# Retention, channel-mixing feed-forward and relative-bias attention layer over eight sequences

A Trainium2 kernel in Tile, and a series of changes to it. Each change is traced through the code, then its result is given.

For each of eight sequences the kernel runs a retention block, a channel-mixing feed-forward, a 16-head attention with relative bias and a second feed-forward, each with its residual. The retention, feed-forward and projection stages are Python generators ("lanes") that `step` interleaves on an estimated clock, while `all_maxima` finds the row maxima of each head pair and `all_weighed` forms exponentials and weighted values for groups of two pairs. TensorE writes seven PSUM banks lent through `lend` and an eighth, `acc`. ScalarE and VectorE read the results from PSUM, GpSimd works on SBUF tiles, and stacks of q, k and v pass through DRAM tiles. TensorE keeps the order in which the generators emit its instructions; Tile places the semaphores and hands out tile slots.

## The inputs

The reference program's inputs, by name, type and shape:

~~~text
L0_attn_a_x: float32 [8, 1024, 256]
L0_attn_a_ln_w: float32 [256]
L0_attn_a_ln_b: float32 [256]
L0_attn_a_Wq: float32 [256, 256]
L0_attn_a_Wk: float32 [256, 256]
L0_attn_a_Wv: float32 [256, 512]
L0_attn_a_Wg: float32 [256, 512]
L0_attn_a_g_norm_w: float32 [128]
L0_attn_a_Wo: float32 [512, 256]
L0_attn_b_wq: float32 [256, 256]
L0_attn_b_bq: float32 [256]
L0_attn_b_wk: float32 [256, 256]
L0_attn_b_bk: float32 [256]
L0_attn_b_wv: float32 [256, 256]
L0_attn_b_bv: float32 [256]
L0_attn_b_wo: float32 [256, 256]
L0_attn_b_bo: float32 [256]
L0_attn_b_rel_bias: float32 [32, 16]
L0_ffn_W_r: float32 [256, 256]
L0_ffn_W_k: float32 [256, 256]
L0_ffn_W_v: float32 [256, 256]
L0_ffn_mu_r: float32 [256]
L0_ffn_mu_k: float32 [256]
~~~

## The kernel

This version passes the check below.

~~~python
from contextlib import ExitStack
import numpy as np
import concourse.bass as bass
import concourse.tile as tile
from concourse import mybir
from concourse._compat import with_exitstack
F32 = mybir.dt.float32
F32R = mybir.dt.float32r
BF16 = mybir.dt.bfloat16
AF = mybir.ActivationFunctionType
ALU = mybir.AluOpType
AX = mybir.AxisListType
PSUM = bass.MemoryType.PSUM
DRAM = bass.MemoryType.DRAM
P = 128
B, T, D = 8, 1024, 256
NT = T // P
ND = D // P
HALF = 512
EPS = 1e-5
RH, RDK, RDV = 4, 64, 128
AH, AHD = 16, 16
NG = 4
NPAIR = AH // 2
NBUCK, MAXDIST = 32, 128
Q_PARTS, K_PARTS = (0, 0, 1), (0, 1, 0)
NPART = 2
HROWS = 64
N_STEP = NT - 2
NC, CT = 4, 2 * P
VW = AHD + 1
NJ = 5
NE = 5
LEAD = 40
OTHERS = 1330.0
START = 20.0
SHARE = 1.08
LATER = 1
RETAIN = 1.2
ROW_SHIFT = 3 * AHD
ROW_STEP = ROW_SHIFT + 2
NSTAT = HROWS - ROW_SHIFT
assert ROW_STEP + NPART * N_STEP <= HROWS
NU = 3 * P - 1
HOLD = {
    "s": 2.2, "p": 2.4, "qps": 3.6, "vps": 3.2, "gps": 3.4, "gtp": 1.6, "wps": 1.8, "tps": 2.2,
    "aps": 2.0, "ops": 4.2, "sps": 1.4, "ntp": 2.6, "ftp": 1.6, "kps": 2.0, "rps": 2.0, "yps": 2.1,
    "btp": 2.3, "qkp": 3.0, "bvp": 2.6, "obt": 1.6, "bop": 2.0, "otp": 1.8, "mxp": 1.2,
    "ups": 1.5, "bps": 1.5,
}
_C = {}
_at = 0
for _name, _n in (
    ("ident", P), ("cos", NT * 32), ("sin", NT * 32), ("dec", 2 * RH), ("gc", RH // 2),
):
    _C[_name] = (_at, _at + _n)
    _at += _n
NCONST = _at
def constants():
    f = np.float32
    c = np.zeros((P, NCONST), f)
    def put(name, a):
        c[:, _C[name][0] : _C[name][1]] = a.reshape(P, -1)
    put("ident", np.eye(P, dtype=f))
    i = np.arange(P)
    inv = f(1.0) / f(10000.0) ** (np.arange(0, RDK, 2, dtype=f) / f(RDK))
    freqs = (np.arange(T, dtype=f)[:, None] * inv[None, :]).astype(f).astype(np.float64)
    tok = lambda a: a.astype(f).reshape(NT, P, 32).transpose(1, 0, 2)
    put("cos", tok(np.cos(freqs)))
    put("sin", tok(np.sin(freqs)))
    gamma = 1.0 - 2.0 ** (-5.0 - np.arange(RH))
    dec = np.concatenate(
        [gamma[None, :] ** (-(i[:, None] + 1.0)), EPS * RDK * gamma[None, :] ** (-2 * (i[:, None] + 1.0))],
        axis=1,
    )
    put("dec", dec.astype(f))
    gc = np.zeros((P, RH // 2), f)
    for pr in range(RH // 2):
        gc[:RDK, pr] = gamma[2 * pr] ** P
        gc[RDK:, pr] = gamma[2 * pr + 1] ** P
    put("gc", gc)
    stat = np.zeros((2, NSTAT, T), f)
    blk = np.arange(T) // P
    stat[1, 0:2] = 1.0
    for s in range(N_STEP):
        for part in range(NPART):
            r = 2 + NPART * s + part
            stat[0, r] = (blk >= s + 2)[::-1]
            stat[1, r] = blk == s
    far = np.zeros((NSTAT, NPART + 1), f)
    far[0:2, NPART] = 1.0
    for s in range(N_STEP):
        for part in range(NPART):
            far[2 + NPART * s + part, part] = 1.0
    n = (NU - 1 - np.arange(NU)) - (P - 1)
    half = NBUCK // 2
    large = half + (
        np.log(np.maximum(n, 1).astype(f) / f(half)) / f(np.log(MAXDIST / half)) * f(NBUCK - half)
    ).astype(np.int32)
    bucket = np.maximum(np.where(n < half, n, np.minimum(large, NBUCK - 1)), 0)
    assert (bucket[n >= P] == NBUCK - 1).all()
    hot = np.zeros((NBUCK, NU), f)
    hot[bucket, np.arange(NU)] += 1.0
    hot[0] -= 1.0
    return {"c_main": c, "c_stat": stat, "c_far": far, "c_hot": hot}
def laid_out(inp):
    a = {k: np.asarray(v) for k, v in inp.items()}
    out = {"x": a["L0_attn_a_x"]}
    for k in ("Wq", "Wk", "Wv", "Wg", "Wo"):
        out["a_" + k] = a["L0_attn_a_" + k]
    chan = lambda v: v.reshape(ND, P).T
    out["a_ln"] = np.stack([chan(a["L0_attn_a_ln_w"]), chan(a["L0_attn_a_ln_b"])], axis=1)
    out["a_gn"] = a["L0_attn_a_g_norm_w"].reshape(P, 1)
    for k in ("W_r", "W_k", "W_v"):
        out["f_" + k] = a["L0_ffn_" + k].T
    out["f_mu"] = np.stack([chan(a["L0_ffn_mu_r"]), chan(a["L0_ffn_mu_k"])], axis=1)
    for k in ("wq", "wk", "wv", "wo"):
        out["b_" + k] = a["L0_attn_b_" + k].T
    out["b_bqk"] = np.stack([chan(a["L0_attn_b_bq"]), chan(a["L0_attn_b_bk"])], axis=1)
    out["b_bv"] = chan(a["L0_attn_b_bv"])
    out["b_bo"] = a["L0_attn_b_bo"].reshape(1, D)
    out["b_rel"] = a["L0_attn_b_rel_bias"]
    out.update(constants())
    return {k: np.ascontiguousarray(v) for k, v in out.items()}
@with_exitstack
def layer_kernel(ctx: ExitStack, tc: tile.TileContext, ap: dict, out: bass.AP):
    nc = tc.nc
    x = ap["x"]
    nc.scalar.add_instruction(
        mybir.InstLoadActFuncSet(
            name=nc.get_next_instruction_name(), act_func_set_id=0, ins=[], outs=[],
            engine=mybir.EngineType.Activation,
        )
    )
    cpool = ctx.enter_context(tc.tile_pool(name="const", bufs=1))
    work = ctx.enter_context(tc.tile_pool(name="work", bufs=2))
    psum = ctx.enter_context(tc.tile_pool(name="psum", bufs=2, space=PSUM))
    dram = ctx.enter_context(tc.tile_pool(name="dram", bufs=1, space=DRAM))
    def const(shape, name, dt=F32):
        return cpool.tile(shape, dt, tag=name, name=name)
    def tile2k(tag, bufs=1, dt=F32):
        return work.tile([P, HALF], dt, tag=tag, name=tag, bufs=bufs)
    banks = psum.tile([P, 7, HALF], F32, tag="banks", name="banks", bufs=1)
    until = [0.0] * 7
    clock = [0.0]
    def lend(name, n):
        best = None
        for b in range(7) if n == 1 else (0, 2, 4):
            at = max(clock[0], *until[b : b + n]) if n == 2 else max(clock[0], until[b])
            mate = 0.0 if n == 2 or b == 6 else max(0.0, 0.5 - 0.1 * max(0.0, until[b ^ 1] - at))
            if best is None or (at + mate, at) < best[:2]:
                best = (at + mate, at, b)
        _, at, b = best
        clock[0] = at
        until[b : b + n] = [at + HOLD[name]] * n
        return b
    def room(n):
        if n == 1:
            return min(until)
        return min(max(until[b], until[b + 1]) for b in (0, 2, 4))
    def misc(name):
        return banks[:, lend(name, 1), :]
    def pair(name):
        b = lend(name, 2)
        return banks[:, b : b + 2, :]
    def mm(o, lhsT, rhs, start=True, stop=True, share=1.0):
        nc.tensor.matmul(o, lhsT, rhs, start=start, stop=stop)
        n = 1
        for d in rhs.shape[1:]:
            n *= d
        clock[0] += share * (0.005 + (4 if rhs.dtype == F32 else 1) * max(n, 64) / 2400.0)
    def mm3(o, lhsT, rhs, first, last):
        for n, (i, j) in enumerate(((1, 0), (0, 1), (0, 0))):
            mm(o, lhsT[i], rhs[j], first and n == 0, last and n == 2)
    def turn(o, i):
        nc.tensor.transpose(o, i, ident)
        clock[0] += 0.11
    cm = const([P, NCONST], "cm")
    nc.scalar.dma_start(cm, ap["c_main"])
    def part(name):
        return cm[:, _C[name][0] : _C[name][1]]
    ident = part("ident")
    cos = part("cos").rearrange("p (n d) -> p n d", n=NT)
    sin = part("sin").rearrange("p (n d) -> p n d", n=NT)
    dec, gc = part("dec"), part("gc")
    ln = const([P, 2, ND], "ln")
    nc.scalar.dma_start(ln, ap["a_ln"])
    halves = lambda shape, name: [const(shape, f"{name}{i}", F32R) for i in range(2)]
    wqk, wv_a, wg_a = (halves([P, ND, 2 * D], n) for n in ("wqk", "wv_a", "wg_a"))
    def split(w, names):
        for c in range(ND):
            t = tile2k(f"xo{c % 2}", 2)
            for s, k in enumerate(names):
                n = 2 * D // len(names)
                nc.scalar.dma_start(t[:, s * n : (s + 1) * n], ap[k][c * P : (c + 1) * P])
            nc.scalar.copy(w[0][:, c], t)
            nc.vector.tensor_tensor(w[1][:, c], t, w[0][:, c], ALU.subtract)
    split(wqk, ("a_Wq", "a_Wk"))
    wo_a = const([P, RH, D], "wo_a")
    gn = const([P, 1], "gn")
    qblks = [const([P, RH // 2, 2, P], f"qblk{i}") for i in range(2)]
    for t in qblks:
        nc.gpsimd.memset(t, 0.0)
    mhalf = const([P, NT], "mhalf")
    nc.vector.memset(mhalf, -0.5)
    pms = [const([P, NT, 2, 4], f"pm{i}") for i in range(2)]
    for t in pms:
        nc.vector.memset(t, -3.0e38)
    vst = [const([P, 2, AH, VW], f"vst{i}") for i in range(1)]
    for t in vst:
        nc.gpsimd.memset(t[:, :, :, AHD:VW], 1.0)
    acc = psum.tile([P, HALF], F32, tag="acc", name="acc", bufs=1)
    nc.vector.memset(acc, 0.0)
    stk = [dram.tile([2, HROWS // AHD, AH, AHD, T], F32, name=f"stk{i}", tag=f"stk{i}") for i in range(2)]
    vd = [dram.tile([NG, NT, P, 4 * VW], F32, name=f"vd{i}", tag=f"vd{i}") for i in range(2)]
    xd = [dram.tile([T, D], F32, name=f"xd{i}", tag=f"xd{i}") for i in range(B)]
    od = [dram.tile([NT, P, D], F32, name=f"od{i}", tag=f"od{i}") for i in range(B)]
    ud = dram.tile([AH, NU], F32, name="ud", tag="ud")
    def small(shape, name, bufs=2, dt=F32):
        return work.tile(shape, dt, tag=name, name=name, bufs=bufs)
    mu = const([P, 2, ND], "mu")
    wf = {k: const([P, ND, D], k) for k in ("W_r", "W_k", "W_v")}
    wb = {k: halves([P, ND, D], "b" + k) for k in ("wq", "wk", "wv")}
    wo_b = const([P, ND, D], "wo_b")
    bqk = const([P, 2, ND], "bqk")
    bo = const([2, D], "bo", F32R)
    ones = const([2, P], "ones", F32R)
    def next_ones():
        split(wv_a, ("a_Wv",))
        split(wg_a, ("a_Wg",))
        nc.scalar.dma_start(wo_a, ap["a_Wo"].rearrange("(h p) n -> p h n", p=P))
        nc.scalar.dma_start(gn, ap["a_gn"])
    def scale_out():
        nc.vector.tensor_scalar(wo_a, wo_a, gn, 0.5, ALU.mult, ALU.mult)
    def later():
        while ("q", 0, LATER) not in done:
            yield None
        nc.sync.dma_start(mu, ap["f_mu"])
        for k, t in wf.items():
            nc.sync.dma_start(t, ap["f_" + k].rearrange("(c p) n -> p c n", p=P))
        nc.vector.tensor_scalar(wf["W_v"], wf["W_v"], 0.5, None, ALU.mult)
        for k, w in wb.items():
            t = tile2k("xo0", 2).rearrange("p (c n) -> p c n", c=ND)
            nc.sync.dma_start(t, ap["b_" + k].rearrange("(c p) n -> p c n", p=P))
            by = AHD**-0.5 if k == "wq" else 1.0
            nc.scalar.activation(w[0], t, AF.Copy, scale=by)
            nc.vector.scalar_tensor_tensor(w[1], t, by, w[0], ALU.mult, ALU.subtract)
        nc.sync.dma_start(wo_b, ap["b_wo"].rearrange("(c p) n -> p c n", p=P))
        nc.sync.dma_start(bqk, ap["b_bqk"])
        nc.vector.tensor_scalar(bqk[:, 0, :], bqk[:, 0, :], AHD**-0.5, None, ALU.mult)
        yield 3.0
        rel = small([NBUCK, AH], "rel", 1)
        nc.sync.dma_start(rel, ap["b_rel"])
        hot = tile2k("xo1", 2)
        nc.sync.dma_start(hot[:NBUCK, :NU], ap["c_hot"])
        ups = misc("ups")
        mm(ups[:AH, :NU], rel, hot[:NBUCK, :NU])
        usb = tile2k("xo1", 2)
        nc.vector.tensor_copy(usb[:AH, :NU], ups[:AH, :NU])
        nc.sync.dma_start(ud, usb[:AH, :NU])
        yield 3.0
        bv, bo1 = small([P, ND], "bv", 1), tile2k("ob0")[0:1, :D]
        nc.sync.dma_start(bv, ap["b_bv"])
        nc.sync.dma_start(bo1, ap["b_bo"])
        bps = misc("bps")
        for c in range(ND):
            mm(bps[0:1, :D], bv[:, c : c + 1], wo_b[:, c], c == 0, c == ND - 1)
        nc.vector.tensor_tensor(bo1, bo1, bps[0:1, :D], ALU.add)
        bos = [tile2k("xo1", 2, F32R)[0:1, :D] for _ in range(2)]
        one = tile2k("ob1")[0:2, :P]
        nc.vector.memset(one, 1.0)
        nc.vector.tensor_copy(ones, one)
        nc.vector.tensor_copy(bos[0], bo1)
        nc.vector.tensor_tensor(bos[1], bo1, bos[0], ALU.subtract)
        both = tile2k("xo0", 2)[0:2, :D]
        for i in range(2):
            nc.sync.dma_start(both[i : i + 1], bos[i].bitcast(F32))
        nc.vector.tensor_copy(bo, both)
        yield 1.0
        c_stat = ap["c_stat"]
        for i in range(2):
            nc.sync.dma_start(
                stk[0][i, ROW_SHIFT // AHD],
                bass.AP(tensor=c_stat.tensor, offset=c_stat.offset, ap=[[0, AH], [T, AHD], [1, T]]),
            )
        stat = work.tile([P, T], F32, tag="k", name="stat", bufs=NJ)
        nc.sync.dma_start(stat[:NSTAT], c_stat[1])
        far = small([NSTAT, NPART + 1], "far", 1)
        nc.sync.dma_start(far, ap["c_far"])
        d31, d0 = small([NSTAT, AH], "d31", 1), small([NSTAT, AH], "d0", 1)
        nc.sync.dma_start(d31, ap["b_rel"][NBUCK - 1].partition_broadcast(NSTAT))
        nc.sync.dma_start(d0, ap["b_rel"][0].partition_broadcast(NSTAT))
        nc.vector.tensor_tensor(d31, d31, d0, ALU.subtract)
        fac = small([NSTAT, AH], "fac", 1)
        nc.vector.tensor_scalar(fac, d31, 0.0, far[:, NPART : NPART + 1], ALU.mult, ALU.add)
        for part in range(NPART):
            db = small([NSTAT, AH], f"db{part}", 1, F32R)
            nc.vector.tensor_copy(db, d31)
            nc.vector.tensor_tensor(d31, d31, db.bitcast(F32), ALU.subtract)
            nc.vector.scalar_tensor_tensor(
                fac, db.bitcast(F32), far[:, part : part + 1], fac, ALU.mult, ALU.add
            )
        for h in range(AH):
            kr = work.tile([P, T], F32, tag="k", name="kr", bufs=NJ)[:NSTAT]
            nc.vector.tensor_scalar(kr, stat[:NSTAT], fac[:, h : h + 1], None, ALU.mult)
            for i in range(2):
                nc.sync.dma_start(stk[1][i, ROW_SHIFT // AHD, h], kr)
            if h % 4 == 3:
                yield 0.0
    def swift(alone):
        return nc.vector if alone else nc.gpsimd
    def power(a, n, name):
        y = small([P, n], name + "_y", 4)
        nc.gpsimd.tensor_tensor(y, a, mhalf[:, :n], ALU.pow)
        t = small([P, n], name + "_t", 1)
        nc.gpsimd.tensor_tensor(t, y, y, ALU.mult)
        nc.gpsimd.tensor_tensor(t, t, a, ALU.mult)
        nc.gpsimd.tensor_scalar(t, t, -0.5, 1.5, ALU.mult, ALU.add)
        nc.gpsimd.tensor_tensor(y, y, t, ALU.mult)
        return y
    def rstd(var, n, scale, eps, name):
        a = small([P, n], name + "_a", 1)
        nc.gpsimd.tensor_scalar(a, var, scale, eps, ALU.mult, ALU.add)
        return power(a, n, name)
    def moments(xc, name):
        st = small([P, 2, 6], name + "_st", 1)
        mv = small([P, 2, 2], name + "_mv", 4)
        for n in range(2):
            nc.vector.bn_stats(st[:, n, :], xc[:, n, :])
            nc.vector.bn_aggr(mv[:, n, :], st[:, n, :])
        less = mv[:, :, 0]
        nc.gpsimd.tensor_scalar(less, less, -1.0, 0.0, ALU.mult, ALU.add)
        return mv
    def stats(xc, name):
        mv = moments(xc, name)
        return mv, rstd(mv[:, :, 1], 2, 1.0, EPS, name)
    def turned(src, ps):
        p4 = ps.rearrange("p (c n t) -> p c n t", c=ND, n=2)
        for i in range(2):
            for c in range(ND):
                turn(p4[:, c, i, :], src[:, i, c * P : (c + 1) * P])
        return ps.rearrange("p (c t) -> p c t", c=ND)
    def product(a, b, name):
        m = small([P, 2], name, 4)
        nc.gpsimd.tensor_tensor(m, a, b, ALU.mult)
        return m
    def normed(xc, mv, rs, name):
        z = small([P, 2, D], "z", 2)
        nb = product(mv[:, :, 0], rs, name + "_nb")
        for n in range(2):
            nc.scalar.activation(
                z[:, n], xc[:, n], AF.Identity, scale=rs[:, n : n + 1], bias=nb[:, n : n + 1]
            )
        return z
    def rows_in(ap2, c):
        return ap2[c * CT : (c + 1) * CT, :].rearrange("(n p) d -> p n d", p=P)
    xc = {}
    def retention(b):
        norms = {}
        def prepare(c):
            t = tile2k("xc", 4).rearrange("p (n d) -> p n d", n=2)
            nc.sync.dma_start(t, rows_in(x[b], c))
            xc[b, c] = t
            mv = moments(t, "a")
            a = small([P, 4], "a_a", 1)
            nc.gpsimd.tensor_scalar(a[:, 2:4], mv[:, :, 1], 1.0 + EPS, EPS * EPS, ALU.mult, ALU.add)
            nc.gpsimd.tensor_scalar(a[:, 0:2], mv[:, :, 1], 1.0, EPS, ALU.mult, ALU.add)
            rs = power(a, 4, "a")
            rs1, rz = rs[:, 0:2], rs[:, 2:4]
            s1, m1 = small([P, 2], "a_s1", 4), product(mv[:, :, 0], rs1, "a_m1")
            nc.gpsimd.tensor_scalar(s1, rs1, 1.0, 1.0, ALU.mult, ALU.add)
            norms[c] = mv, rz, s1, m1
        def turn_chunk(c):
            mv, rz, s1, m1 = norms.pop(c)
            t = xc[b, c]
            z = normed(t, mv, rz, "a")
            for n in range(2):
                nc.scalar.activation(
                    t[:, n], t[:, n], AF.Identity, scale=s1[:, n : n + 1], bias=m1[:, n : n + 1]
                )
            ps = turned(z, misc("ntp"))
            nT = [tile2k("nT", 2, F32R).rearrange("p (c t) -> p c t", c=ND) for _ in range(2)]
            zT = z.rearrange("p n d -> p (n d)").rearrange("p (c t) -> p c t", c=ND)
            for t in (nT[0], zT):
                for c in range(ND):
                    nc.scalar.activation(
                        t[:, c], ps[:, c], AF.Identity,
                        scale=ln[:, 0, c : c + 1], bias=ln[:, 1, c : c + 1],
                    )
            swift(b == 0).tensor_tensor(nT[1], zT, nT[0], ALU.subtract)
            return nT
        nTs, tas, vss, gss = {}, {}, {}, {}
        def project(n, w, name):
            ps = misc(name)
            for c in range(ND):
                mm3(ps, [t[:, c, (n % 2) * P : (n % 2 + 1) * P] for t in nTs[n // 2]],
                    [t[:, c] for t in w], c == 0, c == ND - 1)
            return ps
        def queries_keys(n):
            qps = project(n, wqk, "qps")
            q4 = qps.rearrange("p (h s d) -> p h s d", s=2, d=32)
            ta, tb = tile2k("ta", 2), tile2k("tb")
            nc.vector.tensor_tensor(
                ta.rearrange("p (g d) -> p g d", d=32), qps.rearrange("p (g d) -> p g d", d=32),
                cos[:, n, :].unsqueeze(1).to_broadcast([P, 16, 32]), ALU.mult,
            )
            sn = sin[:, n, :].unsqueeze(1).to_broadcast([P, 8, 32])
            a4 = ta.rearrange("p (h s d) -> p h s d", s=2, d=32)
            b4 = tb.rearrange("p (h s d) -> p h s d", s=2, d=32)
            for s in range(2):
                nc.vector.tensor_tensor(b4[:, :, s, :], q4[:, :, 1 - s, :], sn, ALU.mult)
            for s, op in ((0, ALU.subtract), (1, ALU.add)):
                swift(b == 0).tensor_tensor(a4[:, :, s, :], a4[:, :, s, :], b4[:, :, s, :], op)
            tas[n] = ta
        def values(n):
            vps = project(n, wv_a, "vps")
            vss[n] = tile2k("vs", 2)
            for h in range(RH):
                v = slice(h * RDV, (h + 1) * RDV)
                nc.scalar.activation(vss[n][:, v], vps[:, v], AF.Copy, scale=dec[:, h : h + 1])
        def gates(n):
            gps = project(n, wg_a, "gps")
            gs = tile2k("gs", 2)
            nc.scalar.activation(gs, gps, AF.Tanh, scale=0.5)
            nc.vector.scalar_tensor_tensor(gs, gs, 1.0, gps, ALU.add, ALU.mult)
            gss[n] = gs
        def turn_gated(n):
            gtp = misc("gtp")
            gs = gss.pop(n)
            for h in range(RH):
                turn(gtp[:, h * P : (h + 1) * P], gs[:, h * RDV : (h + 1) * RDV])
            nc.scalar.copy(gs, gtp)
            return gs
        def output(n, gT):
            wps = misc("wps")
            for h in range(RH):
                mm(wps[:, :D], gT[:, h * P : (h + 1) * P], wo_a[:, h, :], h == 0, h == RH - 1)
            xn = xc[b, n // 2][:, n % 2, :]
            nc.vector.tensor_tensor(xn, xn, wps[:, :D], ALU.add)
            if n % 2 == 1:
                done.add(("r", b, n // 2))
        def turned_heads(n):
            ta = tas[n]
            tps = misc("tps").rearrange("p (k t) -> p k t", k=4)
            for k in range(4):
                turn(tps[:, k, :], ta[:, k * P : (k + 1) * P])
            qb = qblks[n % 2]
            for hh in range(2):
                r = slice(hh * RDK, (hh + 1) * RDK)
                nc.scalar.copy(qb[r, :, hh, :], tps[r, 0:2, :])
            kT = small([P, 2, P], "kT", 2)
            nc.scalar.copy(kT, tps[:, 2:4, :])
            return qb, kT
        def scores(qb, kT):
            aps = misc("aps")
            for pr in range(2):
                mm(aps[:, pr * 256 : (pr + 1) * 256], kT[:, pr, :],
                   qb[:, pr].rearrange("p h t -> p (h t)"))
            at = tile2k("at")
            nc.scalar.copy(at, aps)
            a3 = at.rearrange("p (h t) -> p h t", h=RH)
            nc.gpsimd.affine_select(
                out=a3, in_=a3, pattern=[[0, RH], [1, P]], compare_op=ALU.is_ge, fill=0.0,
                base=0, channel_multiplier=-1,
            )
            return at
        def attend(n, qb, at, S):
            vs, gs = vss[n], gss[n]
            ops = misc("ops")
            for h in range(RH):
                o = ops[:, h * RDV : (h + 1) * RDV]
                if S is not None:
                    mm(o, qb[:, h // 2, h % 2, :], S[:, h // 2, :], True, False)
                mm(o, at[:, h * P : (h + 1) * P], vs[:, h * RDV : (h + 1) * RDV], S is None, True)
            ss = small([P, RH], "ss")
            junk = small([P, RDV], "junk", 1)
            for h in range(RH):
                nc.scalar.activation(
                    junk, ops[:, h * RDV : (h + 1) * RDV], AF.Square, accum_out=ss[:, h : h + 1]
                )
            nc.vector.tensor_tensor(gs, gs, ops, ALU.mult)
            ra = small([P, RH], "ao_a", 1)
            nc.vector.scalar_tensor_tensor(
                ra, ss, 1.0 / RDV, dec[:, RH : 2 * RH], ALU.mult, ALU.add
            )
            rr = power(ra, RH, "ao")
            g3 = gs.rearrange("p (h v) -> p h v", h=RH)
            swift(b == 0).tensor_tensor(g3, g3, rr.unsqueeze(2).to_broadcast([P, RH, RDV]), ALU.mult)
        def state(n, S):
            ta, vs = tas[n], vss[n]
            sps = misc("sps")[:, : RH // 2 * RDV].rearrange("p (r v) -> p r v", v=RDV)
            for pr in range(2):
                for hh in range(2):
                    h = 2 * pr + hh
                    mm(sps[hh * RDK : (hh + 1) * RDK, pr],
                       ta[:, 256 + h * RDK : 256 + (h + 1) * RDK], vs[:, h * RDV : (h + 1) * RDV])
            S2 = small([P, RH // 2, RDV], "S", 2)
            if S is None:
                nc.vector.tensor_copy(S2, sps)
            else:
                nc.vector.tensor_tensor(S2, S, sps, ALU.add)
            for pr in range(RH // 2):
                nc.scalar.activation(S2[:, pr], S2[:, pr], AF.Copy, scale=gc[:, pr : pr + 1])
            return S2
        S, gT = None, None
        while len(xc) >= 4:
            yield None
        prepare(0)
        yield 7.0
        nTs[0] = turn_chunk(0)
        yield RETAIN
        queries_keys(0)
        if b == 0:
            next_ones()
        yield RETAIN
        values(0)
        while len(xc) >= 4:
            yield None
        prepare(1)
        yield RETAIN
        qb, kT = turned_heads(0)
        yield RETAIN
        gates(0)
        if b == 0:
            scale_out()
        yield RETAIN
        at = scores(qb, kT)
        yield RETAIN
        for n in range(NT):
            more = n + 1 < NT
            if more:
                queries_keys(n + 1)
                done.add(("q", b, n + 1))
                yield RETAIN
            if n > 0:
                gT = turn_gated(n - 1)
                yield RETAIN
            if more:
                values(n + 1)
                yield RETAIN
            attend(n, qb, at, S)
            yield RETAIN
            if more:
                S = state(n, S)
                yield RETAIN
            if n > 0:
                output(n - 1, gT)
                yield RETAIN
            if more:
                qb, kT = turned_heads(n + 1)
                yield RETAIN
                gates(n + 1)
                yield RETAIN
                if n % 2 == 0 and n + 2 < NT:
                    nTs[n // 2 + 1] = turn_chunk(n // 2 + 1)
                    if n // 2 + 2 < NC:
                        while len(xc) >= 4:
                            yield None
                        prepare(n // 2 + 2)
                    yield RETAIN
                at = scores(qb, kT)
                yield RETAIN
        gT = turn_gated(NT - 1)
        yield RETAIN
        output(NT - 1, gT)
        yield RETAIN
    lasts = {}
    def ffn_chunk(xt, b, ch, name, own):
        eng = swift(name == "f" and b == 0 or name == "g" and b == B - 1)
        mv, rs = stats(xt, name)
        yield 7.0
        while ch > 0 and (name, b, ch - 1) not in lasts:
            yield None
        ps = turned(normed(xt, mv, rs, name), misc("ftp"))
        zT = work.tile([P, ND, CT + 1], F32, tag="zT" + own, name="zT", bufs=1)
        if ch == 0:
            nc.gpsimd.memset(zT[:, :, 0:1], 0.0)
        else:
            nc.gpsimd.tensor_copy(zT[:, :, 0:1], lasts[name, b, ch - 1])
        nc.scalar.copy(zT[:, :, 1 : CT + 1], ps)
        prev, cur = zT[:, :, 0:CT], zT[:, :, 1 : CT + 1]
        xk = work.tile([P, ND, CT], F32, tag="xk" + own, name="xk", bufs=1)
        xr = work.tile([P, ND, CT], F32, tag="xr" + own, name="xr", bufs=1)
        eng.tensor_tensor(xk, cur, prev, ALU.subtract)
        for i, t in ((0, xr), (1, xk)):
            for c in range(ND):
                nc.vector.scalar_tensor_tensor(t[:, c], xk[:, c], mu[:, i, c : c + 1], prev[:, c], ALU.mult, ALU.add)
        lasts[name, b, ch] = small([P, ND, 1], name + "_last")
        nc.gpsimd.tensor_copy(lasts[name, b, ch], zT[:, :, CT : CT + 1])
        yield 5.0
        kps = misc("kps").rearrange("p (d t) -> p d t", d=ND)
        for d in range(ND):
            for c in range(ND):
                mm(kps[:, d], wf["W_k"][:, c, d * P : (d + 1) * P], xk[:, c], c == 0, c == ND - 1)
        nc.scalar.activation(xk, kps, AF.Relu)
        eng.tensor_tensor(xk, xk, xk, ALU.mult)
        yield 0.8
        def to_tokens(src, w, name):
            ps = misc(name)
            for i in range(2):
                for c in range(ND):
                    mm(ps[:, i * D : (i + 1) * D], src[:, c, i * P : (i + 1) * P], w[:, c],
                       c == 0, c == ND - 1)
            return ps
        rps = to_tokens(xr, wf["W_r"], "rps")
        er = xr.rearrange("p c t -> p (c t)")
        nc.scalar.activation(er, rps, AF.Tanh, scale=0.5)
        yield 1.8
        yps = to_tokens(xk, wf["W_v"], "yps")
        nc.vector.scalar_tensor_tensor(er, er, 1.0, yps, ALU.add, ALU.mult)
        xf = xt.rearrange("p n d -> p (n d)")
        eng.tensor_tensor(xf, xf, er, ALU.add)
        yield 2.5
    def ffn_front(b):
        for c in range(NC):
            while ("r", b, c) not in done:
                yield None
            yield from ffn_chunk(xc[b, c], b, c, "f", "f")
            done.add(("f", b, c))
    def rows_of(s, b, t0, p):
        d = stk[s][b % 2, p]
        return bass.AP(tensor=d.tensor, offset=d.offset + t0, ap=[[T, P], [P * T, 2], [1, CT]])
    def project_b(b):
        while b >= 2 and (("w", b - 2) not in done or ("p", b - 2) not in done):
            yield None
        for ch in range(NC):
            while ("f", b, ch) not in done:
                yield None
            mv, rs = stats(xc[b, ch], "b")
            yield 7.0
            xt = xc.pop((b, ch))
            ps = turned(normed(xt, mv, rs, "b"), misc("btp"))
            nc.sync.dma_start(rows_in(xd[b], ch), xt)
            hT = [work.tile([P, ND, CT], F32R, tag=f"hT{i}", name="hT", bufs=1) for i in range(2)]
            nc.scalar.copy(hT[0], ps)
            nc.vector.tensor_tensor(hT[1], ps, hT[0], ALU.subtract)
            yield 2.2
            for s, w in ((0, "wq"), (1, "wk")):
                ps = misc("qkp").rearrange("p (k t) -> p k t", k=2)
                for blk in range(2):
                    for c in range(ND):
                        mm3(ps[:, blk], [t[:, c, blk * P : (blk + 1) * P] for t in wb[w]],
                            [t[:, c] for t in hT], c == 0, c == ND - 1)
                pt = [
                    work.tile([P, 2, CT], F32R, tag=f"qk{i}", name=f"qk{i}", bufs=2)
                    for i in range(NPART)
                ]
                res = work.tile([P, 2, CT], F32, tag="res", name="res", bufs=1)
                step = slice(None, None, -1) if s == 0 else slice(None)
                for blk in range(2):
                    bias = bqk[:, s, blk : blk + 1]
                    nc.scalar.activation(res[:, blk, step], ps[:, blk], AF.Identity, bias=bias)
                nc.scalar.copy(pt[0], res)
                swift(b == 0).tensor_tensor(pt[1], res, pt[0], ALU.subtract)
                t0 = (NC - 1 - ch if s == 0 else ch) * CT
                for p, i in enumerate((Q_PARTS, K_PARTS)[s]):
                    nc.sync.dma_start(rows_of(s, b, t0, p), pt[i].bitcast(F32))
                yield 0.3
            vps = misc("bvp")
            for i in range(2):
                for c in range(ND):
                    mm3(vps[:, i * D : (i + 1) * D], [t[:, c, i * P : (i + 1) * P] for t in hT],
                        [t[:, c] for t in wb["wv"]], c == 0, c == ND - 1)
            vs = vst[0]
            nc.scalar.copy(
                vs[:, :, :, 0:AHD], vps.rearrange("p (n h d) -> p n h d", n=2, d=AHD)
            )
            for i in range(2):
                nc.sync.dma_start(
                    vd[b % 2][:, 2 * ch + i].rearrange("g p w -> p g w"),
                    vs[:, i].rearrange("p (g h) d -> p g (h d)", g=NG),
                )
            yield 0.3
        done.add(("j", b))
    stacks = {}
    def load_pair(b, j):
        q = work.tile([P, T], F32R, tag="q", name="q", bufs=NJ)
        k = work.tile([P, T], F32R, tag="k", name="k", bufs=NJ)
        for hh in range(2):
            for s, t in ((1, k), (0, q)):
                nc.sync.dma_start(
                    t[hh * HROWS : (hh + 1) * HROWS, :].bitcast(F32), stk[s][b % 2, :, 2 * j + hh]
                )
        stacks[b, j] = (q, k)
    def two(ps, q, k, qc, kc, queries):
        for hh in range(2):
            r = slice(hh * HROWS, (hh + 1) * HROWS)
            a, m = (k[r, kc], q[r, qc]) if not queries else (q[r, qc], k[r, kc])
            mm(ps[:, hh, :], a, m, share=0.5)
    def near_bias(j, tag, bufs):
        t = work.tile([P, 2, 2 * P], F32, tag=tag, name=tag, bufs=bufs)
        nc.sync.dma_start(
            t, bass.AP(tensor=ud.tensor, offset=ud.offset + 2 * j * NU,
                       ap=[[1, P], [NU, 2], [1, 2 * P]]),
        )
        return t
    def maxima(b, j):
        pm = pms[j % 2]
        hank = near_bias(j, "hk1", 2)
        junk = work.tile([P, 2 * P], BF16, tag="jmax", name="jmax", bufs=1)
        q, k = stacks[b, j]
        for qr in range(NT):
            qb = NT - 1 - qr
            for hf in range(2):
                t = pair("p")
                two(t, q, k, slice(qr * P, (qr + 1) * P), slice(hf * HALF, (hf + 1) * HALF), True)
                near = [kb for kb in (qb - 1, qb) if kb >= 0 and kb // 4 == hf]
                base = 2 * hf
                rest = t
                if near:
                    c0, c1 = (near[0] % 4) * P, (near[-1] % 4 + 1) * P
                    h0 = (near[0] - qb + 1) * P
                    for hh in range(2):
                        nc.vector.tensor_tensor_reduce(
                            out=junk[:, : c1 - c0], in0=t[:, hh, c0:c1],
                            in1=hank[:, hh, h0 : h0 + c1 - c0],
                            scale=1.0, scalar=-3.0e38, op0=ALU.add, op1=ALU.max,
                            accum_out=pm[:, qr, hh, base : base + 1],
                        )
                    base += 1
                    if c0 == 0:
                        rest = t[:, :, c1:]
                    elif c1 == HALF:
                        rest = t[:, :, :c0]
                    else:
                        rest = t.rearrange("p h (a w) -> p h a w", w=P)[:, :, 0:4:3, :]
                nc.vector.tensor_reduce(
                    pm[:, qr, :, base], rest, AX.X if len(rest.shape) == 3 else AX.XY, ALU.max
                )
                yield
    def shift(b, j):
        pm = pms[j % 2]
        mx = small([P, 2, NT], "mx")
        nc.vector.tensor_reduce(
            mx.rearrange("p h n -> p n h"), pm, AX.X, ALU.max, negate=True
        )
        ps = misc("mxp")
        turn(ps[: 2 * NT, :P], mx.rearrange("p h n -> p (h n)"))
        mr = small([2 * NT, 2, P], "mr", 2, F32R)
        nc.scalar.copy(mr[:, 0, :], ps[: 2 * NT, :P])
        nc.vector.tensor_tensor(mr[:, 1, :], ps[: 2 * NT, :P], mr[:, 0, :], ALU.subtract)
        md = dram.tile([2, NT, 2, P], F32, name="md", tag="md", bufs=3)
        nc.sync.dma_start(md.rearrange("h n s t -> (h n) s t"), mr.bitcast(F32))
        q, _ = stacks[b, j]
        for hh in range(2):
            r = hh * HROWS + ROW_SHIFT
            nc.sync.dma_start(
                q[r : r + 2, :].bitcast(F32).rearrange("s (n t) -> s n t", n=NT),
                md[hh].rearrange("n s t -> s n t"),
            )
    def weigh(b, g):
        va = work.tile([P, NT, 4 * VW], F32, tag="va", name="va", bufs=2)
        nc.sync.dma_start(va, vd[b % 2][g].rearrange("n p w -> p n w"))
        hank = [near_bias(2 * g + i, "hk2", 3) for i in range(2)]
        alone = b == B - 1 and g == NG - 1
        for hf in (1, 0):
            def near_of(kt):
                return [qr for qr in (NT - 2 - kt, NT - 1 - kt) if qr >= 0 and qr // 4 == hf]
            kts = sorted(range(NT), key=lambda kt: (not near_of(kt), kt))
            far = sum(not near_of(kt) for kt in kts)
            kts = [kt for n in range(NT) for kt in (kts[n : n + 1] + kts[NT - far + n : NT - far + n + 1])]
            kts = list(dict.fromkeys(kts))
            turns = [kts, [kts[n ^ 1] for n in range(NT)]]
            def values(n, es):
                for j in range(4):
                    kt = turns[j // 2][n]
                    mm(acc[32 * j : 32 * j + VW, :], va[:, kt, j * VW : (j + 1) * VW],
                       es[j // 2][:, j % 2, :], n == 0, n == NT - 1, share=0.28)
            last = None
            for n in range(NT):
                es = []
                for pr in range(2):
                    kt = turns[pr][n]
                    near = near_of(kt)
                    q, k = stacks[b, 2 * g + pr]
                    ps = pair("s")
                    two(ps, q, k, slice(hf * HALF, (hf + 1) * HALF), slice(kt * P, (kt + 1) * P), False)
                    e = work.tile([P, 2, HALF], F32, tag="e2", name="e2", bufs=NE)
                    if near:
                        c0, c1 = (near[0] % 4) * P, (near[-1] % 4 + 1) * P
                        h0 = (near[0] - (NT - 2 - kt)) * P
                        u = hank[pr][:, :, h0 : h0 + c1 - c0]
                        part = e[:, :, c0:c1]
                        if alone:
                            nc.vector.tensor_tensor(part, ps[:, :, c0:c1], u, ALU.add)
                        else:
                            nc.scalar.copy(part, ps[:, :, c0:c1])
                            nc.gpsimd.tensor_tensor(part, part, u, ALU.add)
                        if c0 == P and c1 == 3 * P:
                            cut4 = lambda t: t.rearrange("p h (a w) -> p h a w", w=P)[:, :, 0:4:3, :]
                            nc.scalar.activation(cut4(e), cut4(ps), AF.Exp)
                        else:
                            for a0, a1 in ((0, c0), (c1, HALF)):
                                if a1 > a0:
                                    nc.scalar.activation(e[:, :, a0:a1], ps[:, :, a0:a1], AF.Exp)
                        nc.scalar.activation(part, part, AF.Exp)
                    else:
                        nc.scalar.activation(e, ps, AF.Exp)
                    es.append(e)
                    if pr == 0:
                        yield True
                if last is not None:
                    values(*last)
                last = (n, es)
                yield True
            values(*last)
            o = tile2k("o")
            nc.scalar.copy(o, acc)
            yield False
            tp = misc("otp")
            t4 = tp.rearrange("p (n h d) -> p n h d", n=4, d=32)
            for i in range(4):
                turn(tp[:, i * P : (i + 1) * P], o[:, i * P : (i + 1) * P])
            ri = small([P, 4, 4], "ri")
            nc.vector.reciprocal(ri, t4[:, :, :, AHD])
            on = work.tile([P, 4, 4 * AHD], F32, tag="on", name="on", bufs=1)
            nc.vector.tensor_tensor(
                on.rearrange("p n (h d) -> p n h d", d=AHD),
                t4[:, :, :, 0:AHD], ri.unsqueeze(3).to_broadcast([P, 4, 4, AHD]), ALU.mult,
            )
            nc.sync.dma_start(
                od[b][4 * hf : 4 * hf + 4, :, 64 * g : 64 * g + 64].rearrange("n p d -> p n d"), on
            )
            if g == NG - 1:
                done.add(("w", b, 1 - hf))
        if g == NG - 1:
            done.add(("w", b))
    def back(b, odd):
        for c in range(odd, NC, 2):
            while ("w", b, c // 2) not in done:
                yield None
            xt = work.tile([P, 2, D], F32, tag=f"xo{odd}", name="xo", bufs=2)
            nc.sync.dma_start(xt, rows_in(xd[b], c))
            qr = NT - 2 - 2 * c
            on = work.tile([P, 2, D], F32, tag=f"ob{odd}", name="ob", bufs=1)
            nc.sync.dma_start(on, od[b][qr : qr + 2].rearrange("n p d -> p n d"))
            yield 6.0
            ps = turned(on, misc("obt"))
            oT = on.rearrange("p n d -> p (n d)").rearrange("p (c t) -> p c t", c=ND)
            nc.scalar.copy(oT[:, :, ::-1], ps)
            yield 1.5
            bps = misc("bop")
            for i in range(2):
                mm(bps[:, i * D : (i + 1) * D], ones, bo, True, False)
                for k in range(ND):
                    mm(bps[:, i * D : (i + 1) * D], oT[:, k, i * P : (i + 1) * P], wo_b[:, k],
                       False, k == ND - 1)
            xf = xt.rearrange("p n d -> p (n d)")
            nc.vector.tensor_tensor(xf, xf, bps, ALU.add)
            yield 1.5
            yield from ffn_chunk(xt, b, c, "g", str(odd))
            nc.sync.dma_start(rows_in(out[b], c), xt)
    done = set()
    def lane(make):
        for b in range(B):
            yield from make(b)
    def ahead(b):
        while b >= 2 and ("j", b - 2) not in done:
            yield None
        yield from retention(b)
    def even(b):
        yield from back(b, 0)
    def odd(b):
        yield from back(b, 1)
    fronts = [[lane(project_b), 0.0], [lane(ffn_front), 0.0], [lane(ahead), 0.0], [later(), 0.0]]
    backs = [[lane(even), 0.0], [lane(odd), 0.0]]
    spent = [0.0]
    def step(lanes, now):
        for _ in range(len(lanes)):
            entry = lanes.pop(0)
            if now is not None and entry[1] > now:
                lanes.append(entry)
                continue
            at = clock[0]
            rest = next(entry[0], "end")
            if rest == "end":
                continue
            lanes.append(entry)
            if rest is not None:
                entry[1] = clock[0] + rest
                spent[0] += clock[0] - at
                return True
        return False
    def soonest():
        return min((e[1] for e in fronts + backs), default=0.0)
    def alone(until=None):
        while until not in done if until else fronts or backs:
            if step(fronts, clock[0]) or step(backs, clock[0]):
                continue
            late = [e[1] for e in fronts + backs if e[1] > clock[0]]
            if late:
                clock[0] = min(late)
            elif not (step(fronts, None) or step(backs, None)):
                assert until is None and not fronts and not backs
                break
    def beside(credit):
        while credit > 0.0:
            at = clock[0]
            if not (step(fronts, at) or step(backs, at)):
                break
            credit -= clock[0] - at
        return credit
    def all_maxima():
        todo = None
        load_pair(0, 0)
        for b in range(B):
            for j in range(NPAIR):
                after = (b, j + 1) if j + 1 < NPAIR else (b + 1, 0)
                for n, _ in enumerate(maxima(b, j)):
                    if n == 0 and after[0] < B:
                        if after[1] == 0:
                            alone(("j", after[0]))
                        load_pair(*after)
                    if n == 2 and todo is not None:
                        shift(*todo)
                        todo = None
                    if n == 2 * NT - 1:
                        todo = (b, j)
                        if j == NPAIR - 1:
                            done.add(("p", b))
                    yield
        yield
        shift(*todo)
        yield
    def all_weighed():
        for b in range(B):
            for g in range(NG):
                yield from weigh(b, g)
    alone(("j", 0))
    first, second = all_maxima(), all_weighed()
    total = B * NG * 2 * (2 * NT + 1)
    left = OTHERS - spent[0]
    for _ in range(LEAD):
        next(first)
        beside(START / LEAD)
    credit = 0.0
    for n, unit in enumerate(second):
        if unit:
            next(first, None)
        credit = beside(min(credit + SHARE * (OTHERS - spent[0]) / (total - n), 6.0))
    alone()
    print("others", spent[0], "clock", clock[0], "before", left)
def kernel(**inputs):
    import concourse.bacc as bacc
    from concourse.bass_utils import run_bass_kernel_spmd
    nc = bacc.Bacc(
        "TRN2", target_bir_lowering=False, num_devices=1, dynamic_dma_scratch_size=1024
    )
    arrays = {f"in_{k}": v for k, v in laid_out(inputs).items()}
    aps = {
        k[3:]: nc.dram_tensor(k, v.shape, mybir.dt.from_np(v.dtype), kind="ExternalInput").ap()
        for k, v in arrays.items()
    }
    out = nc.dram_tensor("out_0", (B, T, D), F32, kind="ExternalOutput").ap()
    with tile.TileContext(nc, schedule_with_timeline_sim=True) as tc:
        with tc.manual_schedule(engines={mybir.EngineType.PE}):
            layer_kernel(tc, aps, out)
    r = run_bass_kernel_spmd(nc, [arrays], core_ids=[0])
    return r.results[0]["out_0"]
~~~

## The check

Each version is built for the chip and then run in the instruction-level simulator with its race detector on. The run must end, and the outputs must be finite and agree with the reference within bounds. A version can fail by a data race (a PSUM bank conflict among them), a semaphore race, a deadlock, NaN or inf, wrong values, a read of memory that it has not written, or a refusal by the build. The simulator fills memory that was never written with NaN and refuses most reads of bytes that still belong to an earlier tile. Tile gives a tile its slot at its first write; tiles of one tag take their slots in the order in which the code first writes them, while other ready work may be reordered; a deadlock over slots is found when the kernel is built.

## Change 1, to the kernel above

~~~diff
--- before.py
+++ after.py
@@ -138,8 +138,6 @@
     dram = ctx.enter_context(tc.tile_pool(name="dram", bufs=1, space=DRAM))
     def const(shape, name, dt=F32):
         return cpool.tile(shape, dt, tag=name, name=name)
-    def tile2k(tag, bufs=1, dt=F32):
-        return work.tile([P, HALF], dt, tag=tag, name=tag, bufs=bufs)
     banks = psum.tile([P, 7, HALF], F32, tag="banks", name="banks", bufs=1)
     until = [0.0] * 7
     clock = [0.0]
@@ -189,7 +187,7 @@
     wqk, wv_a, wg_a = (halves([P, ND, 2 * D], n) for n in ("wqk", "wv_a", "wg_a"))
     def split(w, names):
         for c in range(ND):
-            t = tile2k(f"xo{c % 2}", 2)
+            t = work.tile([P, HALF], F32, tag="e", name="wt", bufs=4)
             for s, k in enumerate(names):
                 n = 2 * D // len(names)
                 nc.scalar.dma_start(t[:, s * n : (s + 1) * n], ap[k][c * P : (c + 1) * P])
@@ -218,6 +216,8 @@
     ud = dram.tile([AH, NU], F32, name="ud", tag="ud")
     def small(shape, name, bufs=2, dt=F32):
         return work.tile(shape, dt, tag=name, name=name, bufs=bufs)
+    def tile2k(tag, bufs=1, dt=F32):
+        return work.tile([P, HALF], dt, tag=tag, name=tag, bufs=bufs)
     mu = const([P, 2, ND], "mu")
     wf = {k: const([P, ND, D], k) for k in ("W_r", "W_k", "W_v")}
     wb = {k: halves([P, ND, D], "b" + k) for k in ("wq", "wk", "wv")}
@@ -240,7 +240,7 @@
             nc.sync.dma_start(t, ap["f_" + k].rearrange("(c p) n -> p c n", p=P))
         nc.vector.tensor_scalar(wf["W_v"], wf["W_v"], 0.5, None, ALU.mult)
         for k, w in wb.items():
-            t = tile2k("xo0", 2).rearrange("p (c n) -> p c n", c=ND)
+            t = work.tile([P, ND, D], F32, tag="e", name="wt", bufs=4)
             nc.sync.dma_start(t, ap["b_" + k].rearrange("(c p) n -> p c n", p=P))
             by = AHD**-0.5 if k == "wq" else 1.0
             nc.scalar.activation(w[0], t, AF.Copy, scale=by)
@@ -259,20 +259,20 @@
         nc.vector.tensor_copy(usb[:AH, :NU], ups[:AH, :NU])
         nc.sync.dma_start(ud, usb[:AH, :NU])
         yield 3.0
-        bv, bo1 = small([P, ND], "bv", 1), tile2k("ob0")[0:1, :D]
+        bv, bo1 = small([P, ND], "bv", 1), tile2k("e", 4)[0:1, :D]
         nc.sync.dma_start(bv, ap["b_bv"])
         nc.sync.dma_start(bo1, ap["b_bo"])
         bps = misc("bps")
         for c in range(ND):
             mm(bps[0:1, :D], bv[:, c : c + 1], wo_b[:, c], c == 0, c == ND - 1)
         nc.vector.tensor_tensor(bo1, bo1, bps[0:1, :D], ALU.add)
-        bos = [tile2k("xo1", 2, F32R)[0:1, :D] for _ in range(2)]
-        one = tile2k("ob1")[0:2, :P]
+        bos = [tile2k("e", 4, F32R)[0:1, :D] for _ in range(2)]
+        one = tile2k("e", 4)[0:2, :P]
         nc.vector.memset(one, 1.0)
         nc.vector.tensor_copy(ones, one)
         nc.vector.tensor_copy(bos[0], bo1)
         nc.vector.tensor_tensor(bos[1], bo1, bos[0], ALU.subtract)
-        both = tile2k("xo0", 2)[0:2, :D]
+        both = tile2k("e", 4)[0:2, :D]
         for i in range(2):
             nc.sync.dma_start(both[i : i + 1], bos[i].bitcast(F32))
         nc.vector.tensor_copy(bo, both)
@@ -798,15 +798,15 @@
                         nc.scalar.activation(e, ps, AF.Exp)
                     es.append(e)
                     if pr == 0:
-                        yield True
+                        yield
                 if last is not None:
                     values(*last)
                 last = (n, es)
-                yield True
+                yield
             values(*last)
-            o = tile2k("o")
+            o = tile2k("e", 4)
             nc.scalar.copy(o, acc)
-            yield False
+            yield
             tp = misc("otp")
             t4 = tp.rearrange("p (n h d) -> p n h d", n=4, d=32)
             for i in range(4):
@@ -934,9 +934,8 @@
         next(first)
         beside(START / LEAD)
     credit = 0.0
-    for n, unit in enumerate(second):
-        if unit:
-            next(first, None)
+    for n, _ in enumerate(second):
+        next(first, None)
         credit = beside(min(credit + SHARE * (OTHERS - spent[0]) / (total - n), 6.0))
     alone()
     print("others", spent[0], "clock", clock[0], "before", left)
~~~

The change moves the weight-split, bias and `o` scratch tiles to a four-slot tag `e`, defines `tile2k` later, and advances `first` at every yield of `second`. Two things are to be checked: whether the four `e` slots fit in SBUF beside the other `const` and `work` tiles, and whether each pair's `q` and `k` slots are free before the PE order reaches `maxima` on the pair `NJ` later.

The `const` tiles, rounded to 32 bytes, take 58.84 KiB per partition: 24 for `wqk`, `wv_a` and `wg_a`, 12 for `wb`, 6 for `wf`, 16.84 for the rest. The Trainium skill's SBUF page gives a partition 224 KiB, which leaves at most 165.16. Before the edit `work` sums to 163.66 KiB: 60 for `q`, `k` and `e2`, 42 for 21 `tile2k` slots, 61.66 for the others. Four `e` slots add 8 KiB and only `o` (2 KiB) goes, since `back` still uses `xo0`, `xo1`, `ob0` and `ob1`. `work` needs 169.66 KiB and does not fit.

The second place is broken too. `weigh` now advances `first` 34 times per group, while two pairs of `maxima` take 32 units. Counting groups and pairs from 0, group 5 puts unit 241 = 16·15 + 1, `maxima` on pair 15, ahead of the last scores of pair 10, whose slot pair 15 needs. Scheduling happens on leaving `TileContext`; the pools close earlier, with `layer_kernel`, so the build stops at the space.

Verdict: the build refuses it.

Result: the version was refused by the build.

~~~text
ValueError: Not enough space for pool "work" with 169.65625 kb per partition, max_allocated=0 in MemoryType.SB. There was 164 kb per partition left
  Pool allocated at kernel.py:136
  line 956, in kernel: layer_kernel(tc, aps, out)
~~~

## Change 2, to the kernel above

This one passes the check and is taken as given; some later changes start from it.

~~~diff
--- before.py
+++ after.py
@@ -806,7 +806,7 @@
             values(*last)
             o = tile2k("o")
             nc.scalar.copy(o, acc)
-            yield False
+            yield
             tp = misc("otp")
             t4 = tp.rearrange("p (n h d) -> p n h d", n=4, d=32)
             for i in range(4):
~~~

## Change 3, to the kernel above

~~~diff
--- before.py
+++ after.py
@@ -36,6 +36,8 @@
 START = 20.0
 SHARE = 1.08
 LATER = 1
+NTWO = 3
+BORROW = 0.01
 RETAIN = 1.2
 ROW_SHIFT = 3 * AHD
 ROW_STEP = ROW_SHIFT + 2
@@ -140,29 +142,20 @@
         return cpool.tile(shape, dt, tag=name, name=name)
     def tile2k(tag, bufs=1, dt=F32):
         return work.tile([P, HALF], dt, tag=tag, name=tag, bufs=bufs)
-    banks = psum.tile([P, 7, HALF], F32, tag="banks", name="banks", bufs=1)
-    until = [0.0] * 7
+    until = {"two": [0.0] * NTWO, "one": [0.0] * (7 - 2 * NTWO)}
     clock = [0.0]
-    def lend(name, n):
-        best = None
-        for b in range(7) if n == 1 else (0, 2, 4):
-            at = max(clock[0], *until[b : b + n]) if n == 2 else max(clock[0], until[b])
-            mate = 0.0 if n == 2 or b == 6 else max(0.0, 0.5 - 0.1 * max(0.0, until[b ^ 1] - at))
-            if best is None or (at + mate, at) < best[:2]:
-                best = (at + mate, at, b)
-        _, at, b = best
+    def lend(name, kind):
+        at = max(clock[0], until[kind].pop(0))
         clock[0] = at
-        until[b : b + n] = [at + HOLD[name]] * n
-        return b
-    def room(n):
-        if n == 1:
-            return min(until)
-        return min(max(until[b], until[b + 1]) for b in (0, 2, 4))
+        until[kind].append(at + HOLD[name])
+        shape = [P, 2, HALF] if kind == "two" else [P, HALF]
+        return psum.tile(shape, F32, tag=kind, name=name, bufs=len(until[kind]))
     def misc(name):
-        return banks[:, lend(name, 1), :]
+        if BORROW and until["two"][0] + BORROW < max(until["one"][0], clock[0]):
+            return lend(name, "two")[:, 0, :]
+        return lend(name, "one")
     def pair(name):
-        b = lend(name, 2)
-        return banks[:, b : b + 2, :]
+        return lend(name, "two")
     def mm(o, lhsT, rhs, start=True, stop=True, share=1.0):
         nc.tensor.matmul(o, lhsT, rhs, start=start, stop=stop)
         n = 1
~~~

The change replaces the standing `banks` tile and its `lend` bookkeeping with fresh PSUM tiles of tags `two` and `one`, letting `misc` borrow a `two` tile. Two things are to be checked: whether the `two`, `one` and `acc` tiles together fit the eight PSUM banks, and whether every tile's readers can finish, in the fixed PE order, before the next tile of its tag needs the slot.

A `two` tile is `[P, 2, HALF]` F32, 4 KiB or two banks, and `lend` passes `bufs=3` once its pop and append are done: six banks. `one` has 7 - 2·3 = 1 slot of one bank, and `acc` takes one. That is exactly the eight banks of 2 KiB on the Trainium skill's PSUM page. A borrowed tile is used only through `[:, 0, :]`, and each reader covers only columns that its own matmuls or turns wrote.

In every generator a lent tile is filled by PE and read by ScalarE or VectorE with no `yield` and no second `lend` in between. All of a tile's readers are thus emitted before the next tile of its tag is first written, so PSUM slot waits point only to earlier work. The readers' SBUF outputs do likewise: `e2` has five slots and at most four live tiles.

Only the load of pair 2g + 5, at unit 32g + 65 of `first`, waits for later work: scores of pair 2g at unit 32g + 70. Its first user, `maxima`, starts at 32g + 81. No circle closes.

Verdict: it passes the check.

Result: the version passed the check.

## Change 4, on top of change 2

~~~diff
--- before.py
+++ after.py
@@ -36,6 +36,8 @@
 START = 20.0
 SHARE = 1.08
 LATER = 1
+NTWO = 3
+BORROW = 0.01
 RETAIN = 1.2
 ROW_SHIFT = 3 * AHD
 ROW_STEP = ROW_SHIFT + 2
@@ -934,9 +936,8 @@
         next(first)
         beside(START / LEAD)
     credit = 0.0
-    for n, unit in enumerate(second):
-        if unit:
-            next(first, None)
+    for n, _ in enumerate(second):
+        next(first, None)
         credit = beside(min(credit + SHARE * (OTHERS - spent[0]) / (total - n), 6.0))
     alone()
     print("others", spent[0], "clock", clock[0], "before", left)
~~~

The change adds the constants `NTWO` and `BORROW` and drops the `if unit` test, so that `first` advances at every yield of `second`. Two things are to be checked: whether `project_b` can always finish when `all_maxima` calls `alone` for the next batch, and whether `weigh` releases each pair's `q` and `k` slots before the PE order reaches `maxima` on the pair `NJ` later.

`project_b(b)` waits for `("w", b - 2)` and `("p", b - 2)`. `all_maxima` calls `alone(("j", b))` at unit 128b - 15 of `first`, after 128b - 55 yields of `second`, and `("w", b - 2)` is set once 136(b - 1) yields have passed. That is 201 against 136 for b = 2 and 841 against 816 for b = 7, and `all_maxima` set `("p", b - 2)` earlier, so the first place holds. `NTWO` and `BORROW` are read nowhere.

A group of `weigh` yields 34 times and each yield now advances `first`, while two pairs of `maxima` take 32 units. Count groups and pairs from 0. Group 5 emits its last scores of pair 10 after 170 + 17 + 14 = 201 yields, when `first` has done 40 + 201 = 241 units. Unit 241 = 16·15 + 1 is the first of `maxima` on pair 15.

PE thus reaches pair 15 first. Its load needs a `q` and a `k` slot; all five belong to pairs 10 to 14. Pair 10 is freed only by its last scores, which stand behind pair 15 on PE. The circle is closed.

Verdict: it deadlocks.

Result: the version deadlocked.

~~~text
DeadlockException: Deadlock detected!
Tile zT_9438 (needed by I-9439, InstMemset from kernel.py::579) is waiting for a slot of tag 'zT0' of pool 'work' (bufs=1); all of that tag's slots are held by zT_7873.
Tile k_7191 (needed by I-7192, InstDMACopy from kernel.py::683) is waiting for a slot of tag 'k' (without tag= or offset=, a tile's tag is its name) of pool 'work' (bufs=5); all of that tag's slots are held by k_5285, k_5595, k_6051, k_6459, k_6856.
Tile q_7190 (needed by I-7193, InstDMACopy from kernel.py::683) is waiting for a slot of tag 'q' (without tag= or offset=, a tile's tag is its name) of pool 'work' (bufs=5); all of that tag's slots are held by q_5284, q_5594, q_6050, q_6458, q_6855.
[cut]
~~~

## Change 5, on top of change 2

~~~diff
--- before.py
+++ after.py
@@ -218,6 +218,8 @@
     ud = dram.tile([AH, NU], F32, name="ud", tag="ud")
     def small(shape, name, bufs=2, dt=F32):
         return work.tile(shape, dt, tag=name, name=name, bufs=bufs)
+    def tile2k(tag, bufs=1, dt=F32):
+        return work.tile([P, HALF], dt, tag=tag, name=tag, bufs=bufs)
     mu = const([P, 2, ND], "mu")
     wf = {k: const([P, ND, D], k) for k in ("W_r", "W_k", "W_v")}
     wb = {k: halves([P, ND, D], "b" + k) for k in ("wq", "wk", "wv")}
@@ -240,7 +242,7 @@
             nc.sync.dma_start(t, ap["f_" + k].rearrange("(c p) n -> p c n", p=P))
         nc.vector.tensor_scalar(wf["W_v"], wf["W_v"], 0.5, None, ALU.mult)
         for k, w in wb.items():
-            t = tile2k("xo0", 2).rearrange("p (c n) -> p c n", c=ND)
+            t = work.tile([P, ND, D], F32, tag="e", name="wt", bufs=4)
             nc.sync.dma_start(t, ap["b_" + k].rearrange("(c p) n -> p c n", p=P))
             by = AHD**-0.5 if k == "wq" else 1.0
             nc.scalar.activation(w[0], t, AF.Copy, scale=by)
@@ -251,28 +253,28 @@
         yield 3.0
         rel = small([NBUCK, AH], "rel", 1)
         nc.sync.dma_start(rel, ap["b_rel"])
-        hot = tile2k("xo1", 2)
+        hot = tile2k("e", 4)
         nc.sync.dma_start(hot[:NBUCK, :NU], ap["c_hot"])
         ups = misc("ups")
         mm(ups[:AH, :NU], rel, hot[:NBUCK, :NU])
-        usb = tile2k("xo1", 2)
+        usb = tile2k("e", 4)
         nc.vector.tensor_copy(usb[:AH, :NU], ups[:AH, :NU])
         nc.sync.dma_start(ud, usb[:AH, :NU])
         yield 3.0
-        bv, bo1 = small([P, ND], "bv", 1), tile2k("ob0")[0:1, :D]
+        bv, bo1 = small([P, ND], "bv", 1), tile2k("e", 4)[0:1, :D]
         nc.sync.dma_start(bv, ap["b_bv"])
         nc.sync.dma_start(bo1, ap["b_bo"])
         bps = misc("bps")
         for c in range(ND):
             mm(bps[0:1, :D], bv[:, c : c + 1], wo_b[:, c], c == 0, c == ND - 1)
         nc.vector.tensor_tensor(bo1, bo1, bps[0:1, :D], ALU.add)
-        bos = [tile2k("xo1", 2, F32R)[0:1, :D] for _ in range(2)]
-        one = tile2k("ob1")[0:2, :P]
+        bos = [tile2k("e", 4, F32R)[0:1, :D] for _ in range(2)]
+        one = tile2k("e", 4)[0:2, :P]
         nc.vector.memset(one, 1.0)
         nc.vector.tensor_copy(ones, one)
         nc.vector.tensor_copy(bos[0], bo1)
         nc.vector.tensor_tensor(bos[1], bo1, bos[0], ALU.subtract)
-        both = tile2k("xo0", 2)[0:2, :D]
+        both = tile2k("e", 4)[0:2, :D]
         for i in range(2):
             nc.sync.dma_start(both[i : i + 1], bos[i].bitcast(F32))
         nc.vector.tensor_copy(bo, both)
@@ -798,13 +800,13 @@
                         nc.scalar.activation(e, ps, AF.Exp)
                     es.append(e)
                     if pr == 0:
-                        yield True
+                        yield
                 if last is not None:
                     values(*last)
                 last = (n, es)
-                yield True
+                yield
             values(*last)
-            o = tile2k("o")
+            o = tile2k("e", 4)
             nc.scalar.copy(o, acc)
             yield
             tp = misc("otp")
@@ -934,9 +936,8 @@
         next(first)
         beside(START / LEAD)
     credit = 0.0
-    for n, unit in enumerate(second):
-        if unit:
-            next(first, None)
+    for n, _ in enumerate(second):
+        next(first, None)
         credit = beside(min(credit + SHARE * (OTHERS - spent[0]) / (total - n), 6.0))
     alone()
     print("others", spent[0], "clock", clock[0], "before", left)
~~~

The change moves scratch tiles of `later` and the `o` tile of `weigh` to a four-slot tag `e`, repeats the `tile2k` definition, and advances `first` at every yield of `second`. Two things are to be checked: whether `first` stays close enough to `weigh` for the `NJ` slots of `q` and `k`, and whether SBUF has room for the `e` slots beside all other tiles.

`weigh` yields 17 times per half, 34 per group, and every yield now advances `first`, while two pairs of `maxima` take 32 units. Counting groups and pairs from 0, 201 yields have passed when group 5 emits its last scores of pair 10, so `first` has done 40 + 201 = 241 units. Unit 241 = 16·15 + 1 starts `maxima` on pair 15, which needs a slot that those scores free. The first place is a deadlock in the PE order.

`const` takes 58.84 KiB per partition. With the 224 KiB of the Trainium skill's SBUF page, at most 165.16 KiB remain for `work`. `work` held 163.66 KiB: 60 for `q`, `k` and `e2`, 42 for 21 `tile2k` slots and 61.66 for the others. Four `e` slots add 8 KiB. `split` and `back` keep `xo0`, `xo1`, `ob0` and `ob1`, so only the 2 KiB of `o` goes, and the sum is 169.66 KiB.

Slots are scheduled on leaving `TileContext`, after the pools of `layer_kernel` have closed, so the missing space is met first.

Verdict: the build refuses it.

Result: the version was refused by the build.

~~~text
ValueError: Not enough space for pool "work" with 169.65625 kb per partition, max_allocated=0 in MemoryType.SB. There was 164 kb per partition left
  Pool allocated at kernel.py:136
  line 958, in kernel: layer_kernel(tc, aps, out)
~~~

## Change 6, on top of change 3

~~~diff
--- before.py
+++ after.py
@@ -233,7 +233,7 @@
             nc.sync.dma_start(t, ap["f_" + k].rearrange("(c p) n -> p c n", p=P))
         nc.vector.tensor_scalar(wf["W_v"], wf["W_v"], 0.5, None, ALU.mult)
         for k, w in wb.items():
-            t = tile2k("xo0", 2).rearrange("p (c n) -> p c n", c=ND)
+            t = work.tile([P, ND, D], F32, tag="e", name="wt", bufs=4)
             nc.sync.dma_start(t, ap["b_" + k].rearrange("(c p) n -> p c n", p=P))
             by = AHD**-0.5 if k == "wq" else 1.0
             nc.scalar.activation(w[0], t, AF.Copy, scale=by)
~~~

The change gives the staging tile `t` for the `wb` weights in `later` its own tag `e` with four slots, in place of a tile of `xo0`. Two things are to be checked: whether each `wt` tile keeps its weights until both the `nc.scalar.activation` and the `scalar_tensor_tensor` have read them, and whether SBUF can hold the four `e` slots beside all other tiles.

`wb` has the three keys `wq`, `wk` and `wv`, so the loop creates three `wt` tiles for four `e` slots. Each is written by one DMA and read by `nc.scalar.activation` and then `scalar_tensor_tensor`, both emitted before the next `wt`. Tile releases a tile only after all its accessors, so no `wt` is overwritten while it is still to be read. The first place holds.

A `wt` tile is 2·256 F32 values, 2 KiB per partition, so tag `e` adds 8 KiB to `work`. Nothing goes in return: `split` and `back` still use `xo0` with two slots. Before the edit `work` took 163.66 KiB: 60 for `q`, `k` and `e2`, 42 for 21 `tile2k` slots, 12 for the `xk` and `xr` tags, 10 for `hk1` and `hk2`, and 39.66 for the others. It now needs 171.66.

`const` takes 58.84 KiB, of which 24 are `wqk`, `wv_a` and `wg_a`. The Trainium skill's SBUF page gives 224 KiB per partition, so at most 165.16 KiB remain, even with no DMA scratch. `work` does not fit.

Verdict: the build refuses it.

Result: the version was refused by the build.

~~~text
ValueError: Not enough space for pool "work" with 171.65625 kb per partition, max_allocated=0 in MemoryType.SB. There was 164 kb per partition left
  Pool allocated at kernel.py:138
  line 950, in kernel: layer_kernel(tc, aps, out)
~~~
